# A change to a kernel

A Trainium2 kernel in Tile for eight cores. Each change is traced through the code before it is run; then its result is given, and at the end why.

## The inputs

From the reference program:

~~~python
kernel_name = 'mk_decoder_preln_d1_seqx_r4_4040d3'
~~~

The reference program's inputs, by name, type and shape, before any split over the cores:

~~~text
x: bfloat16 [16, 128, 256]
ctx_1024: bfloat16 [16, 128, 256]
L0_attn_w_q: bfloat16 [256, 256]
L0_attn_w_k: bfloat16 [256, 256]
L0_attn_w_v: bfloat16 [256, 256]
L0_xattn_Wq: bfloat16 [8, 128, 256]
L0_xattn_bq: bfloat16 [8, 128]
L0_xattn_Wk: bfloat16 [8, 128, 256]
L0_xattn_bk: bfloat16 [8, 128]
L0_xattn_Wv: bfloat16 [8, 128, 256]
L0_xattn_bv: bfloat16 [8, 128]
L0_xattn_Wc: bfloat16 [256, 1024]
L0_xattn_bc: bfloat16 [256]
L0_ffn_rw1: bfloat16 [256, 256]
L0_ffn_rb1: bfloat16 [256]
L0_ffn_rw2: bfloat16 [256, 8]
L0_ffn_rb2: bfloat16 [8]
L0_ffn_ew1: bfloat16 [8, 256, 512]
L0_ffn_eb1: bfloat16 [8, 512]
L0_ffn_ew2: bfloat16 [8, 512, 256]
L0_ffn_eb2: bfloat16 [8, 256]
~~~

## The kernel

This version passes the check below.

~~~python
from contextlib import ExitStack
import ml_dtypes
import numpy as np
import concourse.bass as bass
import concourse.tile as tile
from concourse import mybir
ALL = ("core_a", "core_b", "hbm")
F32 = mybir.dt.float32
BF16 = mybir.dt.bfloat16
AF = mybir.ActivationFunctionType
OP = mybir.AluOpType
AX = mybir.AxisListType
PE_ORDER = """
c0 c1 wqkT c0 c1 headA wvT ctxT headB c0 c1 c0 c1 A t0 c0 t1 c1 t2 c0 t3 c1 t4 t5 c0 t6 t7 c1 R
c0 c0 B bias z0 z2 c1 c1 z4 c0 z6 c0 z1 z3 c1 z5 c0 z7 c1 c0 c1 c1
""".split()
def input_shard_spec():
    return {
        "x": (ALL, None, None),
        "ctx_1024": (ALL, None, None),
        "L0_xattn_Wq": (ALL, None, None),
        "L0_xattn_Wk": (ALL, None, None),
        "L0_xattn_Wv": (ALL, None, None),
        "L0_xattn_Wc": (None, ALL),
        "L0_xattn_bq": (ALL, None),
        "L0_xattn_bk": (ALL, None),
        "L0_xattn_bv": (ALL, None),
    }
def _constants():
    i = np.arange(128)
    ident = np.eye(128, dtype=np.float32)
    causal = np.where(i[None, :] <= i[:, None], 0.0, -1e30).astype(np.float32)
    theta = np.power(np.float32(10000.0), (-2.0 * (i - 1.0) / 256).astype(np.float32))
    ang = theta.astype(np.float32)[:, None] * i.astype(np.float32)[None, :]
    cos, sin = np.cos(ang), np.sin(ang)
    iota = np.zeros((128, 128), np.float32)
    iota[:, :] = np.arange(128)[None, :]
    a = np.concatenate([ident, causal, cos, sin, iota[:, :8]], axis=1)
    masks = []
    for d in (1, 2, 4, 8):
        diff = i[None, :] - i[:, None]
        ok = (diff % d == 0) & (diff // d >= -31) & (diff // d <= 32)
        masks.append(np.where(ok, 0.0, -1e9))
    b = np.concatenate([m for m in masks for _ in range(2)], axis=1)
    return a.astype(ml_dtypes.bfloat16), b.astype(ml_dtypes.bfloat16)
def kernel(tc, ins, outs):
    nc = tc.nc
    ca_np, cb_np = _constants()
    ca_d = nc.inline_tensor(ca_np, name="const_a")
    cb_d = nc.inline_tensor(cb_np, name="const_b")
    out = outs[0]
    with (
        tc.sbuf_pool(name="w", bufs=1) as wp,
        tc.sbuf_pool(name="s", bufs=2) as sp,
        tc.psum_pool(name="pc0", bufs=1) as pc0,
        tc.psum_pool(name="pc1", bufs=1) as pc1,
        tc.psum_pool(name="ptp", bufs=2) as ptp,
        tc.psum_pool(name="pmp", bufs=2) as pmp,
        tc.psum_pool(name="psc", bufs=2) as psc,
        tc.block(schedule_with_timeline_sim=True),
        ExitStack() as stack,
    ):
        chain = ((pc0, "c0"), (pc1, "c1"))
        warm = wp.tile([128, 512], BF16, name="warm")
        nc.vector.memset(warm[:], 0.5)
        def keep_warm(n, cols=512, rhs=None):
            ps = psc.tile([128, 512], F32, name="sc")
            for _ in range(n):
                nc.tensor.matmul(ps[:, 0:cols], lhsT=warm[:, 0:128], rhs=warm[:, 0:cols] if rhs is None else rhs, start=True, stop=True)
        keep_warm(8)
        def head_weight(eng, key):
            t = wp.tile([128, 256], BF16, name=key)
            eng.dma_start(out=t[:], in_=ins[key][0])
            return t
        nc.scalar.preload_act_table_set("natural_log_exp_and_others")
        sp_order = stack.enter_context(tc.manual_schedule(engines={mybir.EngineType.SP}))
        x_sb = wp.tile([128, 2, 256], BF16, name="x_sb")
        nc.sync.dma_start(out=x_sb[:], in_=ins["x"][:, :, :].rearrange("b p d -> p b d"))
        ca = wp.tile([128, 520], BF16, name="ca")
        nc.sync.dma_start(out=ca[:], in_=ca_d[:, :])
        wqk = wp.tile([128, 2, 2, 256], BF16, name="wqk")
        nc.sync.dma_start(out=wqk[:, 0], in_=ins["L0_attn_w_q"][:, :].rearrange("(p t) d -> p t d", t=2))
        nc.sync.dma_start(out=wqk[:, 1], in_=ins["L0_attn_w_k"][:, :].rearrange("(p t) d -> p t d", t=2))
        Wk = head_weight(nc.sync, "L0_xattn_Wk")
        Wq = head_weight(nc.sync, "L0_xattn_Wq")
        wv_sb = wp.tile([128, 2, 256], BF16, name="wv_sb")
        nc.sync.dma_start(out=wv_sb[:], in_=ins["L0_attn_w_v"][:, :].rearrange("(t p) d -> p t d", p=128))
        ctx_sb = wp.tile([128, 2, 256], BF16, name="ctx_sb")
        nc.sync.dma_start(out=ctx_sb[:], in_=ins["ctx_1024"][:, :, :].rearrange("b p d -> p b d"))
        Wc = wp.tile([128, 2, 128], BF16, name="Wc")
        nc.sync.dma_start(out=Wc[:], in_=ins["L0_xattn_Wc"][:, :].rearrange("(t p) e -> p t e", p=128))
        Wv = head_weight(nc.sync, "L0_xattn_Wv")
        b3 = wp.tile([128, 3], BF16, name="b3")
        for i, key in enumerate(("L0_xattn_bq", "L0_xattn_bk", "L0_xattn_bv")):
            nc.gpsimd.dma_start(out=b3[:, i : i + 1], in_=ins[key][0].unsqueeze(1))
        braw = wp.tile([34, 128], BF16, name="braw")
        nc.gpsimd.dma_start(out=braw[0:2], in_=ins["L0_ffn_rb1"][:].rearrange("(t p) -> t p", p=128))
        nc.gpsimd.dma_start(out=braw[2:34], in_=ins["L0_ffn_eb1"][:, :].rearrange("e (t p) -> (e t) p", p=128))
        bcc = wp.tile([128, 2], BF16, name="bcc")
        nc.gpsimd.dma_start(out=bcc[:], in_=ins["L0_xattn_bc"][:].rearrange("(t p) -> p t", p=128))
        rb2 = wp.tile([1, 8], BF16, name="rb2")
        nc.gpsimd.dma_start(out=rb2[:], in_=ins["L0_ffn_rb2"][:].unsqueeze(0))
        rw2 = wp.tile([128, 2, 8], BF16, name="rw2")
        nc.gpsimd.dma_start(out=rw2[:], in_=ins["L0_ffn_rw2"][:, :].rearrange("(t p) e -> p t e", p=128))
        eb2 = wp.tile([8, 256], BF16, name="eb2")
        nc.gpsimd.dma_start(out=eb2[:], in_=ins["L0_ffn_eb2"][:, :])
        ident = ca[:, 0:128]
        causal = ca[:, 128:256]
        cos = ca[:, 256:384]
        sin = ca[:, 384:512]
        ones = wp.tile([128, 128], BF16, name="ones")
        nc.vector.memset(ones[:], 1.0)
        eps = wp.tile([128, 1], F32, name="eps")
        nc.vector.memset(eps[:], 1e-5)
        payA = wp.tile([128, 516], BF16, name="payA")
        payB = wp.tile([128, 514], BF16, name="payB")
        everyA = wp.tile([128, 8, 516], BF16, name="everyA")
        everyB = wp.tile([128, 8, 514], BF16, name="everyB")
        yout = [wp.tile([128, 256], BF16, name=f"yout{b}") for b in range(2)]
        every = [wp.tile([128, 8, 256], BF16, name=f"every{b}") for b in range(2)]
        cc = stack.enter_context(
            tc.collective(
                replica_groups=[list(range(8))],
                shared_outs=[everyA[:], everyB[:], every[0][:], every[1][:]],
                sems=4,
            )
        )
        def product(pay, lhs, rhs, cols, scol):
            ps = pmp.tile([128, 2, 256], F32, name="mp")
            for k in range(2):
                nc.tensor.matmul(ps[:, k], lhsT=lhs[:, k * 128 : k * 128 + 128], rhs=rhs[:], start=True, stop=True)
            nc.scalar.copy(pay[:, 0:512], ps[:].rearrange("p k d -> p (k d)"))
            n = 2 * len(cols)
            pu = ptp.tile([128, n], F32, name="tp")
            for i, (w, c) in enumerate(cols):
                for k in range(2):
                    nc.tensor.matmul(pu[:, 2 * i + k : 2 * i + k + 1], lhsT=w[:, k * 128 : k * 128 + 128], rhs=b3[:, c : c + 1], start=True, stop=True)
            nc.vector.tensor_copy(pay[:, 512 : 512 + n], pu[:])
        def head_A():
            product(payA, Wk, Wq, [(Wk, 0), (Wq, 1)], 0)
            cc.remote_dma_broadcast_einops(everyA[:], payA[:], remote_sem=cc.sems[0], repeat="R p f -> S p R f")
        def head_B():
            wcTp = ptp.tile([128, 2, 128], BF16, name="tp")
            for j in range(2):
                nc.tensor.transpose(wcTp[:, j], Wc[:, j], ident)
            wcT = wp.tile([128, 256], BF16, name="wcT")
            nc.vector.tensor_copy(wcT[:], wcTp[:].rearrange("p j d -> p (j d)"))
            product(payB, Wv, wcT, [(wcT, 2)], 0)
            cc.remote_dma_broadcast_einops(everyB[:], payB[:], remote_sem=cc.sems[1], repeat="R p f -> S p R f")
            late_loads()
        ew1, ew2 = [], []
        cb = wp.tile([128, 8, 128], BF16, name="cb")
        rw1 = wp.tile([128, 2, 256], BF16, name="rw1")
        def late_loads():
            nc.vector.tensor_copy(cb[0:1, 0, 0:1], payA[0:1, 0:1])
            nc.sync.dma_start(out=cb[:], in_=cb_d[:, :].rearrange("p (h m) -> p h m", h=8))
            nc.vector.tensor_copy(rw1[0:1, 0, 0:1], payB[0:1, 0:1])
            nc.sync.dma_start(out=rw1[:], in_=ins["L0_ffn_rw1"][:, :].rearrange("(t p) e -> p t e", p=128))
            for e in range(0, 8, 2):
                a = wp.tile([128, 2, 2, 512], BF16, name=f"ew1_{e}")
                nc.sync.dma_start(out=a[:], in_=ins["L0_ffn_ew1"][e : e + 2].rearrange("e (t p) h -> p e t h", p=128))
                b = wp.tile([128, 2, 4, 256], BF16, name=f"ew2_{e}")
                nc.sync.dma_start(out=b[:], in_=ins["L0_ffn_ew2"][e : e + 2].rearrange("e (t p) d -> p e t d", p=128))
                ew1.extend([a[:, 0], a[:, 1]])
                ew2.extend([b[:, 0], b[:, 1]])
        iota8 = wp.tile([128, 8], F32, name="iota8")
        nc.gpsimd.tensor_copy(iota8[:], ca[:, 512:520])
        def transposes(dst, blocks, parts=128, evac=None, pool=None):
            n = len(blocks)
            pool, tag = pool
            ps = pool.tile([128, n, parts], BF16, name=tag)
            for j, blk in enumerate(blocks):
                nc.tensor.transpose(ps[:, j, :], blk, ident[0:parts, 0:parts])
            (evac or nc.vector.tensor_copy)(dst, ps[:])
        def layernorm(src, dst, tag):
            st = sp.tile([128, 6], F32, name="st" + tag)
            nc.vector.bn_stats(out=st[:], in_=src)
            mv = sp.tile([128, 2], F32, name="mv" + tag)
            nc.vector.bn_aggr(out=mv[:], in_=st[:])
            lv = sp.tile([128, 1], F32, name="lv" + tag)
            nc.scalar.activation(lv[:], mv[:, 1:2], AF.Ln, bias=eps[:])
            rs = sp.tile([128, 1], F32, name="rs" + tag)
            nc.scalar.activation(rs[:], lv[:], AF.Exp, scale=-0.5)
            nc.vector.tensor_scalar(dst, src, mv[:, 0:1], rs[:], OP.subtract, OP.mult)
        wqkT = wp.tile([128, 2, 2, 2, 128], BF16, name="wqkT")
        wvT = wp.tile([128, 2, 2, 128], BF16, name="wvT")
        x2 = wp.tile([128, 2, 256], F32, name="x2")
        x3 = wp.tile([128, 2, 256], F32, name="x3")
        biasT = wp.tile([128, 1, 34], F32, name="biasT")
        ctxT = wp.tile([128, 2, 2, 128], BF16, name="ctxT")
        ctxF = ctxT[:].rearrange("p k b m -> p k (b m)")
        tT = wp.tile([128, 2, 2, 8, 128], BF16, name="tT")
        Z = wp.tile([128, 2, 8, 256], BF16, name="Z")
        R = wp.tile([8, 256], BF16, name="R")
        gf = wp.tile([128, 8, 2], F32, name="gf")
        bdiag = wp.tile([128, 2, 128], BF16, name="bdiag")
        tT3 = wp.tile([128, 2, 2, 128], BF16, name="tT3")
        acc = wp.tile([128, 2, 256], F32, name="acc")
        def attention(b):
            xn = sp.tile([128, 256], BF16, name="xn")
            layernorm(x_sb[:, b], xn[:], "1")
            xT = sp.tile([128, 2, 128], BF16, name="xT")
            transposes(xT[:], [xn[:, 0:128], xn[:, 128:256]], pool=chain[b])
            yield "xT"
            qk_ps = chain[b][0].tile([128, 2, 2, 128], F32, name=chain[b][1])
            for a in range(2):
                for t in range(2):
                    for k in range(2):
                        nc.tensor.matmul(qk_ps[:, a, t], lhsT=wqkT[:, a, t, k], rhs=xT[:, k], start=(k == 0), stop=(k == 1))
            qk = sp.tile([128, 2, 2, 128], BF16, name="qk")
            nc.scalar.activation(qk[:, 0], qk_ps[:, 0], AF.Copy, scale=1.0 / 16)
            nc.scalar.activation(qk[:, 1], qk_ps[:, 1], AF.Copy)
            yield "qk"
            pc = sp.tile([128, 2, 2, 128], BF16, name="pc")
            psn = sp.tile([128, 2, 2, 128], BF16, name="psn")
            cb4 = cos.unsqueeze(1).to_broadcast([128, 4, 128])
            sb4 = sin.unsqueeze(1).to_broadcast([128, 4, 128])
            flat = qk[:].rearrange("p a t l -> p (a t) l")
            nc.vector.tensor_tensor(pc[:].rearrange("p a t l -> p (a t) l"), flat, cb4, OP.mult)
            nc.vector.tensor_tensor(psn[:].rearrange("p a t l -> p (a t) l"), flat, sb4, OP.mult)
            rot = sp.tile([128, 2, 2, 128], BF16, name="rot")
            nc.vector.tensor_tensor(rot[:, :, 0], pc[:, :, 0], psn[:, :, 1], OP.add)
            nc.vector.tensor_tensor(rot[:, :, 1], pc[:, :, 1], psn[:, :, 0], OP.subtract)
            v_ps = pmp.tile([128, 256], F32, name="mp")
            for k in range(2):
                nc.tensor.matmul(v_ps[:], lhsT=xT[:, k], rhs=wvT[:, k].rearrange("p t e -> p (t e)"), start=(k == 0), stop=(k == 1))
            v = sp.tile([128, 256], BF16, name="v")
            nc.scalar.copy(v[:], v_ps[:])
            s_ps = chain[b][0].tile([128, 128], F32, name=chain[b][1])
            nc.tensor.matmul(s_ps[:], lhsT=ident, rhs=causal, start=True, stop=False)
            yield "v"
            for t in range(2):
                nc.tensor.matmul(s_ps[:], lhsT=rot[:, 0, t], rhs=rot[:, 1, t], start=False, stop=(t == 1))
            nm = sp.tile([128, 1], F32, name="nm")
            nc.vector.tensor_reduce(nm[:], s_ps[:], AX.X, OP.max, negate=True)
            p = sp.tile([128, 128], BF16, name="p")
            sm = sp.tile([128, 1], F32, name="sm")
            nc.scalar.activation(p[:], s_ps[:], AF.Exp, bias=nm[:], accum_out=sm[:])
            ri = sp.tile([128, 1], F32, name="ri")
            nc.vector.reciprocal(ri[:], sm[:])
            yield "s"
            pT = sp.tile([128, 1, 128], BF16, name="pT")
            transposes(pT[:], [p[:]], pool=chain[b])
            yield "pT"
            o_ps = chain[b][0].tile([128, 256], F32, name=chain[b][1])
            nc.tensor.matmul(o_ps[:], lhsT=pT[:, 0], rhs=v[:], start=True, stop=True)
            nc.vector.scalar_tensor_tensor(x2[:, b], o_ps[:], ri[:], x_sb[:, b], OP.mult, OP.add)
            xn = sp.tile([128, 256], BF16, name="xn2")
            layernorm(x2[:, b], xn[:], "2")
            yield "o"
            xT = sp.tile([128, 2, 128], BF16, name="xT2")
            transposes(xT[:], [xn[:, 0:128], xn[:, 128:256]], pool=chain[b])
            yield "xT2"
            P = []
            for g in range(2):
                hs = slice(4 * g, 4 * g + 4)
                sc = psc.tile([128, 4, 128], F32, name="sc")
                nc.tensor.matmul(sc[:], lhsT=ident, rhs=cb[:, hs], start=True, stop=False)
                for h in range(4):
                    nc.tensor.matmul(sc[:, h], lhsT=ident[0:8, 4 * g + h : 4 * g + h + 1].to_broadcast([8, 128]), rhs=R[:, b * 128 : b * 128 + 128], start=False, stop=False)
                for k in range(2):
                    nc.tensor.matmul(sc[:], lhsT=xT[:, k], rhs=tT[:, k, b, hs], start=False, stop=(k == 1))
                nm = sp.tile([128, 4], F32, name="nm8")
                nc.vector.tensor_reduce(nm[:], sc[:], AX.X, OP.max, negate=True)
                p = sp.tile([128, 4, 128], BF16, name=f"p8_{g}")
                sm = sp.tile([128, 4], F32, name="sm8")
                for h in range(4):
                    nc.scalar.activation(p[:, h], sc[:, h], AF.Exp, bias=nm[:, h : h + 1], accum_out=sm[:, h : h + 1])
                ri = sp.tile([128, 4], F32, name="ri8")
                nc.vector.reciprocal(ri[:], sm[:])
                for h in range(4):
                    nc.vector.tensor_scalar(p[:, h], p[:, h], ri[:, h : h + 1], None, OP.mult)
                P.append(p)
                yield f"sc{g}"
            pTs = []
            for g in range(2):
                pT = sp.tile([128, 4, 128], BF16, name=f"pT8_{g}")
                transposes(pT[:], [P[g][:, h] for h in range(4)], pool=chain[b])
                pTs.append(pT)
                yield f"pT8{g}"
            y_ps = chain[b][0].tile([128, 256], F32, name=chain[b][1])
            nc.tensor.matmul(y_ps[:], lhsT=ones[:], rhs=bdiag[:].rearrange("p j d -> p (j d)"), start=True, stop=False)
            for h in range(8):
                nc.tensor.matmul(y_ps[:], lhsT=pTs[h // 4][:, h % 4], rhs=Z[:, b, h], start=False, stop=(h == 7))
            nc.vector.tensor_tensor(x3[:, b], y_ps[:], x2[:, b], OP.add)
            tn = sp.tile([128, 256], BF16, name="tn")
            layernorm(x3[:, b], tn[:], "3")
            nc.gpsimd.tensor_tensor(acc[:, b], x3[:, b], tn[:], OP.add)
            yield "y"
            transposes(tT3[:, :, b], [tn[:, 0:128], tn[:, 128:256]], pool=chain[b])
            yield "xT3"
        def make_wqkT():
            transposes(
                wqkT[:].rearrange("p a t k e -> p (a t k) e"),
                [wqk[:, a, t, k * 128 : k * 128 + 128] for a in range(2) for t in range(2) for k in range(2)],
                pool=(ptp, "tp"),
            )
        def make_wvT():
            transposes(
                wvT[:].rearrange("p k t e -> p (k t) e"),
                [wv_sb[:, t, k * 128 : k * 128 + 128] for k in range(2) for t in range(2)],
                pool=(ptp, "tp"),
            )
        def make_ctxT():
            transposes(
                ctxT[:].rearrange("p k b m -> p (k b) m"),
                [ctx_sb[:, b, k * 128 : k * 128 + 128] for k in range(2) for b in range(2)],
                pool=(ptp, "tp"),
            )
        def make_R():
            ps = pmp.tile([8, 256], F32, name="mp")
            for k in range(2):
                nc.tensor.matmul(ps[:], lhsT=everyA[:, :, 512 + k], rhs=ctxF[:, k], start=(k == 0), stop=(k == 1))
            nc.scalar.copy(R[:], ps[:])
        def make_t(h):
            ps = pmp.tile([128, 2, 256], F32, name="mp")
            for j in range(2):
                for k in range(2):
                    nc.tensor.matmul(ps[:, j], lhsT=everyA[:, h, k * 256 + j * 128 : k * 256 + j * 128 + 128], rhs=ctxF[:, k], start=(k == 0), stop=(k == 1))
            if h % 2 == 1:
                for j in range(2):
                    nc.scalar.activation(tT[:, j, :, h], ps[:, j].rearrange("p (b m) -> p b m", b=2), AF.Identity, bias=gf[:, h, j : j + 1])
            else:
                nc.vector.tensor_tensor(
                    tT[:, :, :, h],
                    ps[:].rearrange("p j (b m) -> p j b m", b=2),
                    gf[:, h].unsqueeze(2).unsqueeze(3).to_broadcast([128, 2, 2, 128]),
                    OP.add,
                )
        def make_z(i):
            b, h = i % 2, i // 2 * 2
            ps = pmp.tile([128, 2, 256], F32, name="mp")
            for i in range(2):
                for k in range(2):
                    nc.tensor.matmul(ps[:, i], lhsT=ctxT[:, k, b], rhs=everyB[:, h + i, k * 256 : k * 256 + 256], start=(k == 0), stop=(k == 1))
            (nc.vector.tensor_copy if (h // 2 + b) % 4 == 3 else nc.scalar.copy)(Z[:, b, h : h + 2], ps[:])
        def make_biases():
            bsum = wp.tile([128, 2], F32, name="bsum")
            nc.vector.tensor_reduce(bsum[:], everyB[:, :, 512:514].rearrange("p h j -> p j h"), AX.X, OP.add)
            nc.vector.tensor_tensor(bsum[:], bsum[:], bcc[:], OP.add)
            for j in range(2):
                nc.vector.tensor_scalar(bdiag[:, j], ident, bsum[:, j : j + 1], None, OP.mult)
            transposes(biasT[:], [braw[:, :]], parts=34, pool=(ptp, "tp"))
        c = [attention(0), attention(1)]
        steps = {
            "wqkT": make_wqkT,
            "wvT": make_wvT,
            "ctxT": make_ctxT,
            "A": lambda: (cc.wait_inc(cc.sems[0], 16, acquire=[everyA[:]]), nc.vector.tensor_copy(gf[:], everyA[:, :, 514:516])),
            "B": lambda: cc.wait_inc(cc.sems[1], 16, acquire=[everyB[:]]),
            "R": make_R,
            "bias": make_biases,
            "c0": lambda: next(c[0]),
            "c1": lambda: next(c[1]),
            "headA": head_A,
            "headB": head_B,
        }
        for i in range(8):
            steps[f"t{i}"] = lambda i=i: make_t(i)
            steps[f"z{i}"] = lambda i=i: make_z(i)
        for step in PE_ORDER:
            steps[step]()
        def tok(k):
            return tT3[:, k].rearrange("p b l -> p (b l)")
        h1 = wp.tile([128, 2, 256], BF16, name="h1")
        for t in range(2):
            ps = pmp.tile([128, 256], F32, name="mp")
            for k in range(2):
                nc.tensor.matmul(ps[:], lhsT=rw1[:, k, t * 128 : t * 128 + 128], rhs=tok(k), start=(k == 0), stop=(k == 1))
            nc.scalar.activation(h1[:, t], ps[:], AF.Silu, bias=biasT[:, 0, t : t + 1])
        wgt = wp.tile([128, 2, 8], F32, name="wgt")
        wgtb = wp.tile([128, 2, 8], BF16, name="wgtb")
        for b in range(2):
            ps = chain[b][0].tile([128, 8], F32, name=chain[b][1])
            nc.tensor.matmul(ps[:], lhsT=ones[0:1], rhs=rb2[:], start=True, stop=False)
            for k in range(2):
                nc.tensor.matmul(ps[:], lhsT=h1[:, k, b * 128 : b * 128 + 128], rhs=rw2[:, k], start=False, stop=(k == 1))
            lg = sp.tile([128, 8], F32, name="lg")
            nc.vector.tensor_copy(lg[:], ps[:])
            m8 = sp.tile([128, 8], F32, name="m8")
            nc.vector.max(out=m8[:], in_=lg[:])
            ix = sp.tile([128, 8], mybir.dt.uint32, name="ix")
            nc.vector.max_index(out=ix[:], in_max=m8[:], in_values=lg[:])
            ixf = sp.tile([128, 2], F32, name="ixf")
            nc.vector.tensor_copy(ixf[:], ix[:, 0:2])
            df = sp.tile([128, 1], F32, name="df")
            nc.vector.tensor_tensor(df[:], m8[:, 0:1], m8[:, 1:2], OP.subtract)
            th = sp.tile([128, 1], F32, name="th")
            nc.scalar.activation(th[:], df[:], AF.Tanh, scale=0.5)
            ww = sp.tile([128, 2], F32, name="ww")
            nc.vector.tensor_scalar(ww[:, 0:1], th[:], 0.5, 0.5, OP.mult, OP.add)
            nc.vector.tensor_scalar(ww[:, 1:2], th[:], -0.5, 0.5, OP.mult, OP.add)
            w1 = sp.tile([128, 8], F32, name="w1")
            nc.vector.tensor_scalar(w1[:], iota8[:], ixf[:, 0:1], ww[:, 0:1], OP.is_equal, OP.mult)
            w2 = sp.tile([128, 8], F32, name="w2")
            nc.vector.tensor_scalar(w2[:], iota8[:], ixf[:, 1:2], ww[:, 1:2], OP.is_equal, OP.mult)
            nc.vector.tensor_tensor(wgt[:, b], w1[:], w2[:], OP.add)
            nc.vector.tensor_copy(wgtb[:, b], wgt[:, b])
            wps = chain[b][0].tile([8, 128], BF16, name=chain[b][1])
            nc.tensor.transpose(wps[:], wgtb[:, b], ident)
            wT = sp.tile([8, 128], BF16, name="wT")
            nc.vector.tensor_copy(wT[:], wps[:])
            ps = chain[b][0].tile([128, 256], F32, name=chain[b][1])
            nc.tensor.matmul(ps[:], lhsT=wT[:], rhs=eb2[:], start=True, stop=True)
            nc.vector.tensor_tensor(acc[:, b], ps[:], acc[:, b], OP.add)
        eh = [wp.tile([128, 4, 256], BF16, name=f"eh{e}") for e in range(8)]
        def mm2(e, b):
            ps = psc.tile([128, 256], F32, name="sc")
            for t in range(4):
                nc.tensor.matmul(ps[:], lhsT=eh[e][:, t, b * 128 : b * 128 + 128], rhs=ew2[e][:, t], start=(t == 0), stop=(t == 3))
            dst = acc[:, b] if e < 7 else yout[b][:]
            nc.vector.scalar_tensor_tensor(dst, ps[:], wgt[:, b, e : e + 1], acc[:, b], OP.mult, OP.add)
        for e in range(8):
            for t in range(4):
                pool = (ptp, pmp)[t % 2]
                ps = pool.tile([128, 256], F32, name=("tp", "mp")[t % 2])
                for k in range(2):
                    nc.tensor.matmul(ps[:], lhsT=ew1[e][:, k, t * 128 : t * 128 + 128], rhs=tok(k), start=(k == 0), stop=(k == 1))
                c = 2 + e * 4 + t
                nc.scalar.activation(eh[e][:, t], ps[:], AF.Silu, bias=biasT[:, 0, c : c + 1])
            mm2(e, 0)
        for e in range(8):
            mm2(e, 1)
        for b in range(2):
            cc.remote_dma_broadcast_einops(every[b][:], yout[b][:], remote_sem=cc.sems[2 + b], repeat="R p f -> S p R f")
            cc.wait_inc(cc.sems[2 + b], 16, acquire=[every[b][:]])
            nc.sync.dma_start(out=out[b::2, :, :].rearrange("r p f -> p r f"), in_=every[b][:])
~~~

## The check

Each version is built for the chip and then run in the instruction-level simulator with its race detector on. The run must end, and the outputs must be finite and agree with the reference within bounds. A version can fail by a data race, a semaphore race, a deadlock, NaN or inf, wrong values, a read of memory that it has not written, or a refusal by the build. The simulator fills memory that was never written with NaN and refuses most reads of bytes that still belong to an earlier tile. Tile gives a tile its slot at its first write; tiles of one tag take their slots in the order in which the code first writes them, while other ready work may be reordered; a deadlock over slots is found when the kernel is built.

## Change 1, to the kernel above

~~~diff
--- before.py
+++ after.py
@@ -11,7 +11,7 @@
 OP = mybir.AluOpType
 AX = mybir.AxisListType
 PE_ORDER = """
-c0 c1 wqkT c0 c1 headA wvT ctxT headB c0 c1 c0 c1 A t0 c0 t1 c1 t2 c0 t3 c1 t4 t5 c0 t6 t7 c1 R
+c0 c1 wqkT c0 c1 headA wvT ctxT headB c0 c1 c0 c1 A R t0 c0 t1 c1 t2 c0 t3 c1 t4 t5 c0 t6 t7 c1
 c0 c0 B bias z0 z2 c1 c1 z4 c0 z6 c0 z1 z3 c1 z5 c0 z7 c1 c0 c1 c1
 """.split()
 def input_shard_spec():
@@ -135,7 +135,7 @@
             for i, (w, c) in enumerate(cols):
                 for k in range(2):
                     nc.tensor.matmul(pu[:, 2 * i + k : 2 * i + k + 1], lhsT=w[:, k * 128 : k * 128 + 128], rhs=b3[:, c : c + 1], start=True, stop=True)
-            nc.vector.tensor_copy(pay[:, 512 : 512 + n], pu[:])
+            nc.scalar.copy(pay[:, 512 : 512 + n], pu[:])
         def head_A():
             product(payA, Wk, Wq, [(Wk, 0), (Wq, 1)], 0)
             cc.remote_dma_broadcast_einops(everyA[:], payA[:], remote_sem=cc.sems[0], repeat="R p f -> S p R f")
@@ -177,10 +177,13 @@
             nc.vector.bn_stats(out=st[:], in_=src)
             mv = sp.tile([128, 2], F32, name="mv" + tag)
             nc.vector.bn_aggr(out=mv[:], in_=st[:])
-            lv = sp.tile([128, 1], F32, name="lv" + tag)
-            nc.scalar.activation(lv[:], mv[:, 1:2], AF.Ln, bias=eps[:])
             rs = sp.tile([128, 1], F32, name="rs" + tag)
-            nc.scalar.activation(rs[:], lv[:], AF.Exp, scale=-0.5)
+            if tag == "3":
+                nc.gpsimd.tensor_scalar(rs[:], mv[:, 1:2], 1e-5, -0.5, OP.add, OP.pow)
+            else:
+                lv = sp.tile([128, 1], F32, name="lv" + tag)
+                nc.scalar.activation(lv[:], mv[:, 1:2], AF.Ln, bias=eps[:])
+                nc.scalar.activation(rs[:], lv[:], AF.Exp, scale=-0.5)
             nc.vector.tensor_scalar(dst, src, mv[:, 0:1], rs[:], OP.subtract, OP.mult)
         wqkT = wp.tile([128, 2, 2, 2, 128], BF16, name="wqkT")
         wvT = wp.tile([128, 2, 2, 128], BF16, name="wvT")
@@ -269,7 +272,7 @@
                 ri = sp.tile([128, 4], F32, name="ri8")
                 nc.vector.reciprocal(ri[:], sm[:])
                 for h in range(4):
-                    nc.vector.tensor_scalar(p[:, h], p[:, h], ri[:, h : h + 1], None, OP.mult)
+                    (nc.gpsimd if h == 0 else nc.vector).tensor_scalar(p[:, h], p[:, h], ri[:, h : h + 1], None, OP.mult)
                 P.append(p)
                 yield f"sc{g}"
             pTs = []
@@ -317,7 +320,7 @@
             for j in range(2):
                 for k in range(2):
                     nc.tensor.matmul(ps[:, j], lhsT=everyA[:, h, k * 256 + j * 128 : k * 256 + j * 128 + 128], rhs=ctxF[:, k], start=(k == 0), stop=(k == 1))
-            if h % 2 == 1:
+            if h in (1, 3, 5, 6, 7):
                 for j in range(2):
                     nc.scalar.activation(tT[:, j, :, h], ps[:, j].rearrange("p (b m) -> p b m", b=2), AF.Identity, bias=gf[:, h, j : j + 1])
             else:
@@ -329,11 +332,11 @@
                 )
         def make_z(i):
             b, h = i % 2, i // 2 * 2
-            ps = pmp.tile([128, 2, 256], F32, name="mp")
+            ps = ptp.tile([128, 2, 256], F32, name="tp")
             for i in range(2):
                 for k in range(2):
                     nc.tensor.matmul(ps[:, i], lhsT=ctxT[:, k, b], rhs=everyB[:, h + i, k * 256 : k * 256 + 256], start=(k == 0), stop=(k == 1))
-            (nc.vector.tensor_copy if (h // 2 + b) % 4 == 3 else nc.scalar.copy)(Z[:, b, h : h + 2], ps[:])
+            nc.scalar.copy(Z[:, b, h : h + 2], ps[:])
         def make_biases():
             bsum = wp.tile([128, 2], F32, name="bsum")
             nc.vector.tensor_reduce(bsum[:], everyB[:, :, 512:514].rearrange("p h j -> p j h"), AX.X, OP.add)
@@ -414,10 +417,11 @@
             for t in range(4):
                 pool = (ptp, pmp)[t % 2]
                 ps = pool.tile([128, 256], F32, name=("tp", "mp")[t % 2])
-                for k in range(2):
-                    nc.tensor.matmul(ps[:], lhsT=ew1[e][:, k, t * 128 : t * 128 + 128], rhs=tok(k), start=(k == 0), stop=(k == 1))
                 c = 2 + e * 4 + t
-                nc.scalar.activation(eh[e][:, t], ps[:], AF.Silu, bias=biasT[:, 0, c : c + 1])
+                for part in (slice(0, 128), slice(128, 256)) if e < 2 else (slice(0, 256),):
+                    for k in range(2):
+                        nc.tensor.matmul(ps[:, part], lhsT=ew1[e][:, k, t * 128 : t * 128 + 128], rhs=tok(k)[:, part], start=(k == 0), stop=(k == 1))
+                    nc.scalar.activation(eh[e][:, t, part], ps[:, part], AF.Silu, bias=biasT[:, 0, c : c + 1])
             mm2(e, 0)
         for e in range(8):
             mm2(e, 1)
~~~

### Trace

1. The hunks, in order.
   - `PE_ORDER`: `R` moves from after the last `c1` of line one to right after `A`. This touches the `mp` tag, `R`, `everyA` and `ctxT`.
   - `product`: the copy of `pu` (tag `tp`) into `pay[:, 512:512+n]` moves from Vector to Scalar.
   - `layernorm`: for tag "3", `rs` comes from one GpSimd `tensor_scalar` with add and pow on `mv`. The Ln/Exp pair and `lv` remain for tags "1" and "2".
   - Scores: the normalisation of head 0 of each group moves to GpSimd (`p8_g`, `ri8`).
   - `make_t`: h = 6 moves from the Vector branch to the Scalar branch.
   - `make_z`: the PSUM tile moves from `mp` to `tp`, and all evacuations go to Scalar.
   - FFN: for e < 2 each hidden tile is computed and activated in two column halves of one PSUM tile.

2. Does `R` at its new place read anything unready? `make_R` reads `everyA[:, :, 512 + k]` and `ctxF[:, k]`. `A` runs first with `cc.wait_inc(cc.sems[0], 16, acquire=[everyA[:]])`, and `ctxT` comes before `headB`. Counting `c0` in line one gives 2, then 4 before `A`, then 5, 6 and 7 among the t steps. The eighth step, `sc0`, is the first reader of `R[:, ...]` and stands in line two. The writer therefore stays ahead of every reader. The `mp` order is now the two `product` tiles, the v tiles, R, t0, t1 and so on. R's tile is freed by `nc.scalar.copy(R[:], ps[:])`, which needs only its own two matmuls. No cycle arises.

3. Does the Scalar copy of `pu` lose an order? Its shape is [128, 4] for A and [128, 2] for B, fp32 PSUM to bf16 SBUF. The Trainium skill's PSUM page lets ScalarE read PSUM. The broadcast reads `payA[:]` whole and depends on both writers, now two Scalar copies on disjoint columns 0:512 and 512:516. In `late_loads`, Vector reads `payA[0:1, 0:1]`, which the first copy wrote. Nothing else reads the moved bytes, so this closes.

4. Is the GpSimd `rs` legal and right? The operands are `mv[:, 1:2]` and `rs`, both [128, 1] fp32 in SBUF, so no PSUM operand reaches GpSimd. Both scalars are immediates. The value is (var + 1e-5)^-0.5, the same as exp(-0.5·ln(var + 1e-5)). The variance is non-negative, so the base is at least about 1e-5 and no NaN follows. The Trainium skill does not say which ALU operations GpSimd takes, so pow there is a residual doubt about the build. No printed line refuses it.

5. Who writes `rs3` before Vector reads it? The `rs` tile is created before the branch, and the GpSimd instruction writes all of [128, 1]. The following `nc.vector.tensor_scalar(dst, src, mv[:, 0:1], rs[:], ...)` is a tracked read across engines. With `bufs=2` and one use per chain, the two `rs3` tiles take two slots. The next GpSimd neighbour, `nc.gpsimd.tensor_tensor(acc[:, b], ...)`, needs `tn`, which needs `rs`; in code order `rs` comes first, so there is no cycle on the GpSimd queue.

6. Does GpSimd on head 0 race with Vector? For h = 0 GpSimd rewrites `p[:, 0]`, and for h = 1..3 Vector rewrites `p[:, 1]` to `p[:, 3]`. These are disjoint 128-column slices. `ri` is written by Vector's `reciprocal` and read by both, a tracked dependency. `p` is bf16 in SBUF and `ri[:, 0:1]` is an fp32 [128, 1] pointer scalar. Each partition's data stays with the core that owns it, and the producers are other engines. The later `transposes(pT[:], [P[g][:, h] ...])` reads all four slices and so waits on both engines. The shared port between Vector and GpSimd costs time only. If the `B` wait sat on GpSimd, `c0`'s two score steps are issued before it, and the sends for B were issued in `headB`; nothing blocks in a ring.

7. Does h = 6 in `make_t` fit the Scalar branch? The set is 1, 3, 5, 6, 7, leaving 0, 2, 4 on Vector. For h = 6, j = 0: `tT[:, 0, :, 6]` is [128, 2, 128] and `ps[:, 0]` viewed as (b m) is [128, 2, 128]. The bias is `gf[:, 6, 0:1]`, and `gf` was written in step `A`. Index and value equal the broadcast add, so nothing changes numerically.

8. Does `make_z` fit `tp`? [128, 2, 256] fp32 is 2 KiB per partition, one bank. The wqkT transpose tile, [128, 8, 128] bf16, is already 2 KiB. The bank count stays 1+1+2+2+2 = 8. In tag order, the `biasT` transpose comes first, then z0, z2, z4 and so on; each z is freed by one Scalar copy that needs only its four matmuls. For z0: i=0,k=0 starts; k=1 adds; i=1,k=0 starts and clears bits while leaving the finished columns 0:256 as data; k=1 adds. The last, z7, has b = 1, h = 6 and writes `Z[:, 1, 6:8]`. The inner `i` shadows the outer only after `b, h` are fixed. All 16 (b, h) entries are written.

9. FFN halves: can Scalar read columns 0:128 while TensorE writes 128:256 of the same bank? For e = 0, t = 0: two matmuls into `ps[:, 0:128]`, Silu reads them, then two matmuls into `ps[:, 128:256]`, then Silu. The PSUM page makes a same-bank, same-quadrant overlap of two engines an error even on disjoint columns. Both halves are one tile, and Tile orders any two engines' accesses to a bank within one tensor, so the second half's first matmul waits on the first Silu.

10. Does the second `start=True` spoil the first half? It clears bits over the bank, but the first half is complete and already read; data is untouched. The second half's own pair is contiguous: k=0 overwrites, k=1 adds. `tok(k)[:, part]` for the first half is `tT3[:, k, 0]`, for the second `tT3[:, k, 1]`. `eh[e][:, t, part]` gets both halves before `mm2(e, 1)`; `mm2(e, 0)` reads columns 0:128 only.

11. Can an early first half hold a slot in a cycle? It may wait, holding `tp`, for chain 1's `tT3`. Chain 1's remaining steps use `c1` and `sc`, not `tp` or `mp`; all z tiles and both h1 tiles precede these tiles in their tags. `mm2(0, 0)` takes `sc` only after chain 1's score tiles in code order. For e = 2..7 the single slice (0, 256) restores the old loop. No ring forms.

12. Weighing: no race, lost write or cycle is established. The riskiest new access is the Silu on half of a bank that TensorE writes next; Tile's same-bank serialisation within one tile closes it. The residual doubt is pow on GpSimd. The forecast is that this version passes.

Verdict before the run: it passes the check (chance of passing: 85 in 100).

### Result

The version was refused by the build.

~~~text
AssertionError: tensor_scalar on nc.gpsimd: op0=add and op1=pow must each be one of bypass, add, subtract, mult, max, min, is_equal, is_gt, is_ge, is_le, is_lt, the Pool engine's TENSOR_SCALAR op set (neuron-cc: NCC_IXCG966 "Instruction engine check failed (Pool)"; a bit-vector op pair is a Vector-engine-only form there, NCC_IBIR766). not_equal and the bit-vector ops run on nc.vector.tensor_scalar; divide, pow, mod and abs_max on neither engine's tensor_scalar
~~~

## Trying a fix

Step 4 of the trace raised this as its residual doubt and wrongly let it stand. The message's op0=add and op1=pow are the `OP.add, OP.pow` of the tag "3" line; pow is refused on both engines' `tensor_scalar`, so moving the line to Vector cannot help. Restoring Scalar's Ln/Exp supplies `rs`.

~~~diff
--- before.py
+++ after.py
@@ -179,10 +179,7 @@
             nc.vector.bn_aggr(out=mv[:], in_=st[:])
             rs = sp.tile([128, 1], F32, name="rs" + tag)
-            if tag == "3":
-                nc.gpsimd.tensor_scalar(rs[:], mv[:, 1:2], 1e-5, -0.5, OP.add, OP.pow)
-            else:
-                lv = sp.tile([128, 1], F32, name="lv" + tag)
-                nc.scalar.activation(lv[:], mv[:, 1:2], AF.Ln, bias=eps[:])
-                nc.scalar.activation(rs[:], lv[:], AF.Exp, scale=-0.5)
+            lv = sp.tile([128, 1], F32, name="lv" + tag)
+            nc.scalar.activation(lv[:], mv[:, 1:2], AF.Ln, bias=eps[:])
+            nc.scalar.activation(rs[:], lv[:], AF.Exp, scale=-0.5)
             nc.vector.tensor_scalar(dst, src, mv[:, 0:1], rs[:], OP.subtract, OP.mult)
         wqkT = wp.tile([128, 2, 2, 2, 128], BF16, name="wqkT")
~~~

No pow remains, and Ln/Exp gives the same value as in the passing kernel. The `lv3` tiles add only 4 bytes per partition each, as before the change. The other GpSimd `tensor_scalar` uses mult, which the message allows. A second fault could still be hidden in the split FFN halves or the `tp` tiles of `make_z`, but their slot order shows no cycle, so a pass is likely. Chance of passing: 90 in 100.

The patched version passed the check.

The run confirms that the pow line was the only thing the check refused; the patched version was not run on a chip. The patch cures the fault by removing the refused instruction, and adds no order beyond the passing kernel's. It gives up one part of the change, the GpSimd `rs` for tag "3", and keeps the rest. GpSimd could still add 1e-5 ahead of the root; no run tested that. The 4 bytes named in the try are the data of an `lv3` tile; its slot is padded to 32 bytes per partition, as in the passing kernel.

## Why change 1 failed

The rule is the builder's and comes from the message: each ALU op of a `tensor_scalar` has to be one that its engine's form of the instruction takes. It is applied to the instruction itself, so shapes, data and schedule play no part. Before the change no line used `OP.pow`; all three layer norms took the reciprocal root through `AF.Ln` and `AF.Exp` on Scalar.

On a chip. The build refuses this version, so no program exists and nothing reaches a chip.

The trace in hindsight. Step 4 named the right doubt, then closed with "No printed line refuses it", and step 12 forecast a pass. Legality of pow was thus assumed from the absence of a rule. What that step says of operand memory, shapes and arithmetic is correct, but does not bear on the op set.

The printed code gave a warning short of proof: every other GpSimd arithmetic op in the kernel is `OP.add` or, after the change, `OP.mult`. A pair of ops with no precedent deserved a forecast weighted towards refusal.

Step 6's remark about a `B` wait that "sat on GpSimd" is moot: the printed `cc.wait_inc`, called without `block_collective=True`, executes nothing and holds no engine.

To carry over. When a change moves a computation to a GpSimd `tensor_scalar`, check both ALU ops against the set the builder allows there; pow is outside it on GpSimd and, by the message, on Vector's `tensor_scalar` too.
